# A change to a kernel

A Trainium2 kernel in raw Bass. Each change is traced through the code before it is run; then its result is given, and at the end why.

## The inputs

From the reference program:

~~~python
kernel_name = 'mk_vit_tower_cls_d2_tok_img1024_r4_d69e80'
~~~

The reference program's inputs, by name, type and shape:

~~~text
x: float32 [8, 512, 256, 4]
cls_tok: float32 [1, 1, 256]
L0_tok_weight: float32 [256, 4]
L0_tok_weighted_sum: float32 [256, 256]
L0_attn_sf_w: float32 [256, 256]
L0_attn_sf_b: float32 [256]
L0_attn_mask: float32 [256, 256]
L0_attn_wq: float32 [256, 256]
L0_attn_bq: float32 [256]
L0_attn_wk: float32 [256, 256]
L0_attn_bk: float32 [256]
L0_attn_wv: float32 [256, 256]
L0_attn_bv: float32 [256]
L0_attn_wo: float32 [256, 256]
L0_attn_bo: float32 [256]
L0_attn_ff1_w: float32 [1024, 256]
L0_attn_ff1_b: float32 [1024]
L0_attn_ff2_w: float32 [256, 1024]
L0_attn_ff2_b: float32 [256]
L0_attn_g1: float32 [256]
L0_attn_b1: float32 [256]
L0_attn_g2: float32 [256]
L0_attn_b2: float32 [256]
L0_attn_g3: float32 [256]
L0_attn_b3: float32 [256]
L0_ffn_w_gate: float32 [704, 256]
L0_ffn_w_up: float32 [704, 256]
L0_ffn_w_down: float32 [256, 704]
L1_attn_w_in: float32 [1024, 256]
L1_attn_b_in: float32 [1024]
L1_attn_w_conv: float32 [512, 1, 4]
L1_attn_b_conv: float32 [512]
L1_attn_w_xproj: float32 [32, 512]
L1_attn_w_dt: float32 [16, 512]
L1_attn_b_dt: float32 [16]
L1_attn_w_out: float32 [256, 512]
L1_ffn_W_qkv: float32 [256, 768]
L1_ffn_b_qkv: float32 [768]
L1_ffn_W_gate: float32 [256, 8]
L1_ffn_b_gate: float32 [8]
L1_ffn_W_experts: float32 [8, 256, 256]
L1_ffn_b_experts: float32 [8, 256]
~~~

## The kernel

This version passes the check below. Parts that the changes do not touch are left out, as marked.

~~~python
import concourse.bass as bass
from concourse import mybir
from contextlib import ExitStack
import numpy as np
FP32 = mybir.dt.float32
BF16 = mybir.dt.bfloat16
U32 = mybir.dt.uint32
ALU = mybir.AluOpType
ACT = mybir.ActivationFunctionType
AX = mybir.AxisListType.X
P = 128
B, S, D, DP1 = 8, 512, 256, 4
KD = D // P
# ... lines 14 to 16 left out
BLK = 16
DI, DS, DC = 2 * D, 16, 4
E = 8
TB = S // P
NT = 1 + B * TB
TOK = NT * P
EPS = 1e-5
COLS, _at = {}, 0
for _name, _n in (("g1", 2), ("b1", 2), ("g2", 2), ("b2", 2), ("g3", 2), ("b3", 2), ("bq", 2), ("bk", 2),
                  ("ff1_b", 8), ("b_in", 4), ("b_conv", 4), ("w_conv", 16), ("bq1", 2), ("bk1", 2)):
    COLS[_name] = (_at, _n)
    _at += _n
NCOLS = _at
def tiles():
    for s in range(NT):
        yield s, s % 2, s // 2
# ... lines 33 to 43 left out
def past(eng, sem, value):
    if not isinstance(value, int) or value > 0:
        eng.wait_ge(sem, value)
class Chain:
    def __init__(self, eng, sem, base=0):
        self.eng, self.sem, self.base, self.n = eng, sem, base, 0
    def did(self, ins):
        ins.then_inc(self.sem, 1)
        self.n += 1
    def wait(self):
        self.eng.wait_ge(self.sem, self.base + self.n)
    def link(self, ins):
        self.did(ins)
        self.wait()
# ... lines 58 to 61 left out
    def sb(self, name, shape, dt=FP32):
        return self.ctx.enter_context(self.nc.sbuf_tensor(f"{self.name}_{name}", shape, dt))
    def sem(self, name):
        self.used.append(self.nc.alloc_semaphore(f"{self.name}_{name}"))
        return self.used[-1]
# ... lines 67 to 78 left out
def col(env, name, k=0):
    a, n = COLS[name]
    return env.cols[:, a + k:a + k + 1]
class Ahead:
    def __init__(self, region, sem):
        self.region, self.sem, self.at, self.loads = region, sem, 0, []
# ... lines 85 to 108 left out
        for dst, src in self.loads:
            sp.dma_start(dst, src).then_inc(self.sem, 16)
    def wait(self, eng):
        eng.wait_ge(self.sem, 16 * len(self.loads))
# ... lines 113 to 117 left out
        s_in = a.sem("in")
# ... lines 119 to 143 left out
    ps = env.ps
# ... lines 145 to 151 left out
        bias = a.sb("bias", [P, D])
# ... lines 153 to 155 left out
        zT = a.sb("zT", [P, 2, D])
        st = a.sb("st", [P, 6])
        mv = a.sb("mv", [P, 2, 2])
        rs = a.sb("rs", [P, 2, 2])
        t1 = a.sb("t1", [P, 4])
        s_w, s_fold, s_bias, s_wr, s_bc = (a.sem(n) for n in ("w", "fold", "bias", "wr", "bc"))
        s_xin = a.sems("xin", 4)
        s_tok0 = a.sem("tok0")
        s_tok, s_h, s_stat, s_rs, s_x0, s_x0b, s_z, s_T, s_zT, s_sf, s_x, c_dve, c_pool = (
            a.sem(n) for n in ("tok", "h", "stat", "rs", "x0", "x0b", "z", "T", "zT", "sf", "x", "c_dve", "c_pool"))
# ... lines 166 to 228 left out
            def take_zT(s, u):
                act.wait_ge(s_T, s + 1)
                if known(s) >= 2:
                    act.wait_ge(s_sf, s - 1)
                nc.scalar.copy(zT[:, u, :], ps[:, 2 + u, 0:D]).then_inc(s_zT, 1)
# ... lines 234 to 296 left out
        self.nc, self.env = nc, env
        self.st = a.sb("st", [P, 2, 6])
        self.mv = a.sb("mv", [P, 2, 2])
        self.rs = a.sb("rs", [P, 2])
        self.ve = a.sb("ve", [P, 2])
        self.z = a.sb("z", [P, 2, D])
        self.s_stat, self.s_rs, self.s_z, self.c_dve, self.c_pool = (
            a.sem(n) for n in ("stat", "rs", "z", "c_ln", "c_rs"))
    def on_pool(self, pool, s, u):
        nc, env = self.nc, self.env
        pool.wait_ge(self.s_stat, s + 1)
        if known(s) >= 2:
            pool.wait_ge(self.s_z, s - 1)
        nc.gpsimd.tensor_tensor(self.ve[:, u:u + 1], self.mv[:, u, 1:2], env.eps[:, :], ALU.add).then_inc(self.c_pool, 1)
        pool.wait_ge(self.c_pool, s + 1)
        nc.gpsimd.tensor_tensor(self.rs[:, u:u + 1], self.ve[:, u:u + 1], env.mhalf[:, :], ALU.pow).then_inc(self.s_rs, 1)
    def stats(self, dve, src, s, u):
        nc, env = self.nc, self.env
        nc.vector.bn_stats(self.st[:, u, :], src).then_inc(self.c_dve, 1)
        dve.wait_ge(self.c_dve, s + 1)
        nc.vector.memset(env.gap[0:1, :], 0.0)
        nc.vector.bn_aggr(self.mv[:, u, :], self.st[:, u, :]).then_inc(self.s_stat, 1)
    def apply(self, dve, src, s, u, s_T):
        dve.wait_ge(self.s_rs, s + 1)
        if known(s) >= 2:
            dve.wait_ge(s_T, s - 1)
        self.nc.vector.tensor_scalar(self.z[:, u, :], src, self.mv[:, u, 0:1], self.rs[:, u:u + 1],
                                     ALU.subtract, ALU.mult).then_inc(self.s_z, 1)
QK_W = 4 * P
SLOTS = 6
# ... lines 327 to 334 left out
def load_stacks(sp, io, m, b, qs, ks, sem, runs=RUNS):
    for at, n in runs:
        rows = slice(0, 2 * HD * n, 2) if at == 0 else slice(2 * HD * (at - 3) + 1, 2 * HD * (at - 3 + n), 2)
        for dst, slot in ((qs, 0), (ks, SLOTS - n)):
# ... lines 339 to 343 left out
    ps = env.ps
# ... lines 345 to 350 left out
        zT = a.sb("zT", [P, 2, D])
# ... lines 352 to 354 left out
        ln = Norm(nc, env, a)
        s_rep, s_pb, s_bias, s_fold, s_kbd = (a.sem(n) for n in ("rep", "pb", "bias", "fold", "kbd"))
        s_T, s_zT, s_qk, s_v, s_qkf, s_p0, s_rest, s_p1, s_p2, s_va, s_c, s_cls = (
            a.sem(n) for n in ("T", "zT", "qk", "v", "qkf", "p0", "rest", "p1", "p2", "va", "c", "cls"))
# ... lines 359 to 439 left out
            def project(s, u):
                pe.wait_ge(s_zT, s + 1)
                if known(s) >= 2:
                    pe.wait_ge(s_qkf, s - 1)
                for m in range(4):
                    for k in range(KD):
                        last = nc.tensor.matmul(ps[:, 2 + u, m * P:(m + 1) * P],
                                                wqk[m // 2][:, k, (m % 2) * P:(m % 2 + 1) * P],
                                                zT[:, u, k * P:(k + 1) * P], start=(k == 0), stop=(k == KD - 1))
                last.then_inc(s_qk, 1)
                if known(s) >= 2:
                    pe.wait_ge(s_va, s - 1)
                for k in range(KD):
                    last = nc.tensor.matmul(ps[:, 4 + u, 0:D], zT[:, u, k * P:(k + 1) * P], wv[:, k, :],
                                            start=(k == 0), stop=(k == KD - 1))
                last.then_inc(s_v, 1)
# ... lines 456 to 480 left out
            def take_zT(s, u):
                act.wait_ge(s_T, s + 1)
                if known(s) >= 2:
                    act.wait_ge(s_v, s - 1)
                nc.scalar.copy(zT[:, u, :], ps[:, u, 0:D]).then_inc(s_zT, 1)
# ... lines 486 to 620 left out
    def load_stacks(self, sp, io, b, runs=RUNS):
# ... lines 622 to 632 left out
        self.first = Half(self.area, 0, self.s_stacks[0], self.s_values[0])
# ... lines 634 to 654 left out
    ps = env.ps
# ... lines 656 to 670 left out
        s_pv, s_ctxs, s_t, s_o, c_dve = (a.sem(n) for n in ("pv", "ctxs", "t", "o", "c_dve"))
# ... lines 672 to 731 left out
            def turn(n):
                pe.wait_ge(s_ctxs, n + 1)
                past(pe, s_o, n)
                for t in range(TB):
                    last = nc.tensor.transpose(ps[:, 6, t * P:(t + 1) * P], ctx[:, n % 2, t * P:(t + 1) * P],
                                               env.ident[:, :])
                last.then_inc(s_t, 1)
# ... lines 739 to 832 left out
KI = 6
# ... lines 834 to 838 left out
        nb = val.shape[-1] // BLK
        self.ch, self.val, self.spacing = ch, val, spacing
# ... lines 841 to 845 left out
        q.ch.did(nc.vector.tensor_reduce(q.top, q.x_blocks, AX, ALU.max, apply_absolute_value=True))
# ... lines 847 to 867 left out
    for q, sem in zip(rows, done):
# ... lines 869 to 871 left out
class Rounder:
    def __init__(self, ch, x, val, spacing, gap, small):
        def blocks(v):
            return v.rearrange("p (n k) -> p n k", k=BLK)
        nb = val.shape[-1] // BLK
        self.ch, self.val, self.spacing, self.gap = ch, val, spacing, gap
# ... lines 878 to 883 left out
        q.ch.did(nc.vector.tensor_reduce(q.top, q.x_blocks, AX, ALU.max, apply_absolute_value=True))
# ... lines 885 to 893 left out
    for q, sem in zip(rows, masked):
# ... lines 895 to 897 left out
    for q, (sem, value) in zip(rows, gaps):
        dve.wait_ge(sem, value)
        q.ch.did(nc.vector.scalar_tensor_tensor(q.val, q.gap, MAGIC, q.val, ALU.add, ALU.add))
    for q, sem in zip(rows, done):
# ... lines 902 to 904 left out
def pass_mlp(nc, env, io):
    a = Area(nc, "mlp", owes=env.owed)
    ps = env.ps
    KF = FF // P
    T_O, T_Z, X2, FA, FB, F2 = range(6)
    with a.ctx:
# ... lines 911 to 914 left out
        zT = a.sb("zT", [P, D])
# ... lines 916 to 922 left out
        ln = Norm(nc, env, a)
        s_b1, s_b1c, s_g, s_os = (a.sem(n) for n in ("b1s", "b1c", "g", "os"))
        s_A, s_oT, s_xb, s_B, s_x2, s_C, s_zT, s_fa, s_fb, s_ra, s_rb, s_F2, s_hx, s_h, c_pool = (
# ... lines 926 to 931 left out
        def _(pe):
# ... lines 933 to 945 left out
            def project(s):
                pe.wait_ge(s_oT, s + 1)
                past(pe, s_x2, s)
                for k in range(KD):
                    last = nc.tensor.matmul(ps[:, X2, 0:D], oT[:, k * P:(k + 1) * P], wo[:, k, :],
                                            start=(k == 0), stop=(k == KD - 1))
                last.then_inc(s_B, 1)
# ... lines 953 to 1024 left out
        def _(dve):
# ... lines 1026 to 1039 left out
            def add_h(s):
                dve.wait_ge(s_F2, s + 1)
                dve.wait_ge(s_hx, s + 1)
                nc.vector.tensor_tensor(env.h[:, s, :], ps[:, F2, 0:D], env.h[:, s, :], ALU.add).then_inc(s_h, 1)
            def round_weights(n):
                if isinstance(n, int) and n == 0:
                    fp4.wait(dve)
# ... lines 1047 to 1052 left out
            for s, u, n in tiles():
# ... lines 1054 to 1056 left out
                dve.wait_ge(s_xb, s + 1)
# ... lines 1058 to 1067 left out
def pass_fp4(nc, env, io):
    a = Area(nc, "fp4", owed=env.owed)
    ps = env.ps
    GW = I4 // 2
    T_Z, G0, U0, T_H, DN = 0, 1, 3, 5, 7
    with a.ctx:
# ... lines 1074 to 1080 left out
        nm = a.sb("nm", [P, 2])
        nb = a.sb("nb", [P, 2])
        minus = a.sb("minus", [P, 2])
# ... lines 1084 to 1087 left out
        zq = a.sb("zq", [P, D])
        zT = a.sb("zT", [P, D])
        sg, hh, hgap, zgap = (env.o[:, n * KI:(n + 1) * KI, :].rearrange("p k d -> p (k d)")[:, 0:2 * f]
                              .rearrange("p (u f) -> p u f", u=2) for n, f in enumerate((I4, I4, I4, D)))
# ... lines 1092 to 1097 stand in the diff
                               "c_z", "c_h"))
        s_rs, s_z, s_zm, s_hm, s_zg, s_hg, c_rs, s_minus, s_free = (
            a.sem(n) for n in ("rsd", "zn", "zm", "hm", "zg", "hg", "c_rsd", "minus", "free"))
        block = a.block()
        @block.sync
        def _(sp):
            env.ahead["ssm"].start(sp)
# ... lines 1105 to 1109 left out
            for i in range(3):
                sp.dma_start(runs[:, i * n:(i + 1) * n, :], zero.to_broadcast([P, n, BLANK * D])).then_inc(env.s_blank_z, 16)
        @block.tensor
        def _(pe):
            for n in range(3):
                past(pe, s_wc, n - 1)
                for b in range(KI):
                    for k in range(KD):
                        src = pre.wn[n][:, b, k * P:(k + 1) * P] if n < 2 else pre.wn[n][:, k, b * P:(b + 1) * P]
# ... lines 1119 to 1122 left out
            def turn_z(s):
# ... lines 1124 to 1127 left out
                last.then_inc(s_T, 1)
            def gate_up(s, part):
                if part == 0:
                    pe.wait_ge(s_zT, s + 1)
# ... lines 1132 to 1163 left out
        def _(act):
            for n in range(3):
                act.wait_ge(s_wT, n + 1)
                for k in range(KD):
                    if n < 2:
                        dst = (wg, wu)[n][:, k, :].rearrange("p (b t) -> p b t", t=P)
                    else:
                        dst = wd[:, :, k * P:(k + 1) * P]
                    src = ps[:, 3 * (n % 2):3 * (n % 2) + 3, :].rearrange("p c (b k t) -> p (c b) k t", k=KD, t=P)[:, :, k, :]
                    last = nc.scalar.copy(dst, src)
                last.then_inc(s_wc, 1)
            def take_hT(s):
# ... lines 1176 to 1178 left out
                nc.scalar.copy(hT[:, 4:KI, :], ps[:, T_H + 1, 0:2 * P].rearrange("p (k t) -> p k t", t=P)).then_inc(s_hT, 1)
            def apply(s, u):
                act.wait_ge(s_rs, s + 1)
                past(act, s_zr, s - 1)
                nc.scalar.activation(z[:, u, :], env.h[:, s, :], ACT.Identity, bias=nb[:, u:u + 1],
                                     scale=ln.rs[:, u:u + 1]).then_inc(s_z, 1)
            def gaps_h(s, u):
                act.wait_ge(s_hm, s + 1)
                nc.scalar.activation(hgap[:, u, :], hsp[:, u, :], ACT.Relu, bias=minus[:, 0:1], scale=MAGIC).then_inc(s_hg, 1)
            def gaps_z(s, u):
                act.wait_ge(s_zm, s + 1)
                nc.scalar.activation(zgap[:, u, :], zsp[:, u, :], ACT.Relu, bias=minus[:, 0:1], scale=MAGIC).then_inc(s_zg, 1)
            def silu(s, u):
                past(act, s_hh, 2 * s - 2)
                for i in range(2):
                    act.wait_ge(s_gu, 4 * s + i + 1)
                    c = i * GW
                    nc.scalar.activation(sg[:, u, c:c + GW], ps[:, G0 + i, 0:GW], ACT.Silu).then_inc(s_sg, 1)
            act.wait_ge(s_minus, 1)
            apply(0, 0)
            for s, u, n in tiles():
# ... lines 1200 to 1202 left out
                if known(s) >= 1:
                    silu(s - 1, 1 - u)
                if known(s) < NT - 1:
                    apply(s + 1, 1 - u)
                act.wait_ge(s_T, s + 1)
                past(act, s_gu, 4 * s)
# ... lines 1209 to 1214 stand in the diff
                take_hT(s)
        @block.gpsimd
        def _(pool):
            def blocks(v):
                return v.rearrange("p (n k) -> p n k", k=BLK)
            def statistics(s, u):
                pool.wait_ge(ln.s_stat, s + 1)
                past(pool, s_z, s - 1)
                pool.wait_ge(s_minus, 1)
                nc.gpsimd.tensor_tensor(ln.ve[:, u:u + 1], ln.mv[:, u, 1:2], env.eps[:, :], ALU.add)
                nc.gpsimd.tensor_tensor(nm[:, u:u + 1], ln.mv[:, u, 0:1], minus[:, 1:2], ALU.mult).then_inc(c_rs, 1)
                pool.wait_ge(c_rs, 2 * s + 1)
                nc.gpsimd.tensor_tensor(ln.rs[:, u:u + 1], ln.ve[:, u:u + 1], env.mhalf[:, :], ALU.pow).then_inc(c_rs, 1)
                pool.wait_ge(c_rs, 2 * s + 2)
                nc.gpsimd.tensor_tensor(nb[:, u:u + 1], nm[:, u:u + 1], ln.rs[:, u:u + 1], ALU.mult).then_inc(s_rs, 1)
            def scale(s, u, rounded, val, small, free, out, done):
                pool.wait_ge(rounded, s + 1)
                past(pool, free, s)
                nb = val.shape[-1] // BLK
                nc.gpsimd.tensor_tensor(blocks(out), blocks(val[:, u, :]),
                                        small[:, u, 1, :].rearrange("p (n a) -> p n a", a=1).to_broadcast([P, nb, BLK]),
                                        ALU.mult).then_inc(done, 1)
            def scale_z(s, u):
# ... lines 1238 to 1247 stand in the diff
            for s in range(NT - 3, NT):
                scale_h(s, s % 2)
        @block.vector
        def _(dve):
            nc.vector.memset(env.x[:, 0:BLANK, :], 0.0).then_inc(s_blank, 1)
            nc.vector.memset(hq[:, I4:IP], 0.0)
            nc.vector.memset(minus[:, 0:1], -MAGIC)
            nc.vector.memset(minus[:, 1:2], -1.0).then_inc(s_minus, 1)
            def row_z(s, u):
                dve.wait_ge(s_z, s + 1)
# ... lines 1258 to 1270 left out
            def add_h(s):
                dve.wait_ge(s_dn, s + 1)
                nc.vector.tensor_tensor(env.h[:, s, :], ps[:, DN, 0:D], env.h[:, s, :], ALU.add).then_inc(s_h, 1)
            ln.stats(dve, env.h[:, 0, :], 0, 0)
            for s, u, n in tiles():
                if known(s) < NT - 1:
                    if known(s) >= 1:
                        dve.wait_ge(s_rs, s)
                    ln.stats(dve, env.h[:, s + 1, :], s + 1, 1 - u)
# ... lines 1280 to 1282 left out
                normalize_blocks(nc, qs, masked)
                if known(s) >= 2:
                    product(s - 2, u)
# ... lines 1286 to 1291 stand in the diff
                if s < NT - 1:
                    product(s + 1, (s + 1) % 2)
                snap_blocks(dve, nc, row, ((s_hg, s + 1),), (s_hr,))
                add_h(s - 1)
            add_h(NT - 1)
# ... lines 1297 to 1513 stand in the diff
ROUTE = E + E + NT + E * E + NSLOT
GC = E + 2 * NH
BLANK = 5
# ... lines 1517 to 1523 left out
def pass_experts(nc, env, io):
    a = Area(nc, "moe", owed=env.owed)
    ps = env.ps
    T_Z, V, CN, GT = 0, 2, 3, 5
# ... lines 1528 to 1534 left out
    with a.ctx:
# ... lines 1536 to 1553 left out
        zT = a.sb("zT", [P, 4, D])
# ... lines 1555 to 1573 left out
        after = room.rearrange("p a t -> p (a t)")[0:1, 0:2 * NSLOT * E].rearrange("p (n j e) -> p n j e", n=2, e=E)
# ... lines 1575 to 1586 left out
        st = a.sb("st", [P, 2, 2, 6])
        mv = a.sb("mv", [P, 2, 2, 2])
        rs = a.sb("rs", [P, 2, 2])
        ve = a.sb("ve", [P, 2, 2])
        nm = a.sb("nm", [P, 2, 2])
        no = a.sb("no", [P, 1])
        warm = a.sb("warm", [P, 1])
        bias_4 = a.sb("bias_4", [P, 4])
        s_u, s_e, s_l, s_m, s_a, s_ys, s_y0, s_h0, s_mm, s_h, c_dve = (
            a.sem(n) for n in ("u", "e", "l", "m", "a", "ysc", "y0s", "h0", "mm", "h", "c_dve"))
        s_fold, s_kq, s_kq0, s_in, s_wT, s_wTs, s_M, s_wg, s_bc, s_q0 = (
            a.sem(n) for n in ("fold", "kqs", "kq0", "in", "wTp", "wTs", "M", "wgs", "bcs", "q0"))
        s_stat, s_rs, s_z, c_ln, c_rs = (a.sem(n) for n in ("stat", "rss", "zs_", "c_ln", "c_rs"))
        s_T, s_zT, s_g, s_mx, s_ex, s_qk, s_v, s_p0, s_rest, s_p1, s_p2, s_va = (
            a.sem(n) for n in ("T", "zTs", "gs", "mx", "exs", "qk", "vs", "p0", "rests", "p1", "p2", "va"))
# ... lines 1602 to 1672 left out
        def _(pe):
# ... lines 1674 to 1698 left out
            def gate(s):
                pe.wait_ge(s_zT, s + 1)
                past(pe, s_chosen, s)
                past(pe, s_place, s - 1)
                if s == 1:
                    pe.wait_ge(s_wg, KD)
                    pe.wait_ge(s_bc, 1)
                b, width = (0, E) if s == 0 else ((s - 1) // TB, GC)
                for k in range(KD):
                    last = nc.tensor.matmul(ps[:, GT, 0:width], zT[:, s % 4, k * P:(k + 1) * P], wgc[:, k, b, 0:width],
                                            start=(k == 0), stop=(k == KD - 1), skip_group_check=True)
                last.then_inc(s_g, 1)
# ... lines 1711 to 1752 left out
            def totals(s):
                for j in range(2):
                    last = nc.tensor.matmul(ps[:, CN, 0:E], tri[:, 1, :], chosen[:, s % 3, j, :], start=False, stop=False,
                                            skip_group_check=True)
# ... lines 1757 to 1797 left out
            def turn(j):
                pe.wait_ge(s_zs[j % NY], 16 * (j // NY + 1))
                past(pe, s_dz, j - 1)
                for k in range(KD):
                    last = nc.tensor.transpose(ps[:, D_T[j % 2], k * P:(k + 1) * P], zs[j % NY][:, k * P:(k + 1) * P],
                                               env.ident[:, :])
                last.then_inc(s_dT, 1)
# ... lines 1805 to 1854 left out
            def take_zT(s):
                act.wait_ge(s_T, s + 1)
                past(act, s_qk, s - 4)
                past(act, s_v, s - 3)
                nc.scalar.copy(zT[:, s % 4, :], ps[:, T_Z, 0:D]).then_inc(s_zT, 1)
# ... lines 1860 to 1994 left out
            def stats(p):
                u = (p + 1) % 2
                dve.wait_ge(*((s_h, p + 1) if p >= 0 else (s_h0, 1)))
                past(dve, s_rs, p)
                for i, s in enumerate(members(p)):
                    last = nc.vector.bn_stats(st[:, u, i, :], env.h[:, s, :])
                last.then_inc(c_ln, 1)
                dve.wait_ge(c_ln, p + 2)
                nc.vector.memset(env.gap[0:1, :], 0.0)
                for i, s in enumerate(members(p)):
                    last = nc.vector.bn_aggr(mv[:, u, i, :], st[:, u, i, :])
                last.then_inc(s_stat, 1)
# ... lines 2007 to 2144 left out
        rows = HD * SLOTS + 3
# ... lines 2146 to 2195 left out
    def turn(self, k):
        return (self.s - k) // 4 if self.i is None else self.i + (self.s - k) // 4
# ... lines 2198 to 2200 left out
def pass_attend(nc, env, io):
    a = Area(nc, "attend", owes=env.keep.used)
    ps = env.ps
    R = HD * SLOTS
    CR, KR, NR = 72, 96, 104
    SPLIT = slice(KR, NR + HALF)
    GROUPS = ((0, 3), (32, 2), (64, 1))
    RING = 3
    SC, MX, CTX, MISC = 0, RING, 2 * RING, 2 * RING + 1
# ... lines 2210 to 2360 left out
            def turn(group, parity, before, count):
                pe.wait_ge(s_ctxs, group + 1)
                past(pe, before, count)
                for t in range(TB):
                    last = nc.tensor.transpose(ps[:, MISC, t * P:(t + 1) * P], ctx[:, parity, t * P:(t + 1) * P],
                                               env.ident[:, :])
                last.then_inc(s_t, 1)
# ... lines 2368 to 2669 left out
        env = Lasting()
        env.keep, env.owed = keep, []
        env.h = keep.sb("h", [P, NT, D])
        env.x = keep.sb("x", [P, NT, D])
        env.o = keep.sb("o", [P, NT, D])
        env.ident = keep.sb("ident", [P, P])
        env.cols = keep.sb("cols", [P, NCOLS])
        env.ones = keep.sb("ones", [P, P])
        env.mhalf = keep.sb("mhalf", [P, 1])
        env.eps = keep.sb("eps", [P, 1])
        env.qk0 = keep.sb("qk0", [P, 4, B])
        env.kbd = keep.sb("kbd", [P, KD, NH])
        env.head_mask = keep.sb("head_mask", [P, KD, NH])
        env.gap = keep.sb("gap", [P, 1])
        env.ps = keep.ctx.enter_context(nc.psum_tensor("ps", [P, 8, 512], FP32))
        env.gap_pool = keep.sb("gap_pool", [P, 1])
        env.first_mx = keep.sb("first_mx", [P, 2, TB, HALF])
# ... lines 2687 to 2690 left out
        env.take_wait_dve, env.take_wait_pool = take_wait_dve, take_wait_pool
        env.early = [keep.sb("early0", [P, 6400]), keep.sb("early1", [P, 5400])]
        env.ahead = {}
# ... lines 2694 to 2704 left out
        w.w_in, w.w_pr, w.b_z = w.matrix(io["w_inT"]), w.matrix(io["w_prT"]), w.rows(io["b_z"])
# ... lines 2706 to 2718 left out
        env.pos = env.early[0][:, at:at + 2 * NT].bitcast(U32).rearrange("p (s j) -> p s j", j=2)
        env.gates = env.early[0][:, at + 2 * NT:at + 4 * NT].rearrange("p (s j) -> p s j", j=2)
        env.heads = Heads(env, keep)
        env.cs = env.early[1][:, env.heads.end:env.heads.end + (NT - 1) * GC].rearrange("p (n c) -> p n c", c=GC)
        env.s_blank, env.s_blank_z, env.s_last, env.s_late = (
            keep.sem(n) for n in ("blank", "blank_z", "last", "late"))
        env.planes = env.x.rearrange("p n d -> p (n d)")[:, BLANK * D:BLANK * D + 5 * SEQ].rearrange("p (n t) -> p n t", n=5)
# ... lines 2726 to 2735 left out
def kernel(**inputs):
# ... lines 2737 to 2742 left out
    def cols(v):
# ... lines 2744 to 2748 left out
    sent = {
# ... lines 2750 to 2757 left out
        "wqT": by_element(i["L0_attn_wq"].T),
        "wkT": by_element(i["L0_attn_wk"].T),
        "wvT": i["L0_attn_wv"].T,
        "bv": row("L0_attn_bv"),
        "woT": i["L0_attn_wo"].T,
        "bo": row("L0_attn_bo"),
        "ff1T": i["L0_attn_ff1_w"].T,
        "ff2T": i["L0_attn_ff2_w"].T,
        "ff2_b": row("L0_attn_ff2_b"),
# ... lines 2767 to 2775 stand in the diff
        "W_qkv": _np.concatenate([by_element(i["L1_ffn_W_qkv"][:, 0:D]), by_element(i["L1_ffn_W_qkv"][:, D:2 * D]),
                                  i["L1_ffn_W_qkv"][:, 2 * D:]], axis=1),
        "W_gate": i["L1_ffn_W_gate"],
# ... lines 2779 to 2781 left out
        "b_v1": i["L1_ffn_b_qkv"][2 * D:].reshape(1, -1),
        "route": _np.concatenate([CAP * _np.arange(E), _np.arange(E), P * _np.arange(NT),
                                  _np.tril(_np.ones((E, E))).reshape(-1), _np.arange(NSLOT)]).reshape(1, -1).astype(_np.float32),
# ... lines 2785 to 2796 left out
    arrays, io = {}, {}
# ... lines 2798 to 2800 left out
        io[name] = nc.dram_tensor(f"in_{name}", a.shape, _mybir.dt.from_np(a.dtype), kind="ExternalInput").ap()
# ... lines 2802 to 2806 left out
def scratch(nc, io):
    io["qk_parts"] = nc.dram_tensor("qk_parts", (2, SLOTS, P, NT, P), BF16, kind="Internal").ap()
    io["v_all"] = nc.dram_tensor("v_all", (NT, P, NH * (HD + 1)), FP32, kind="Internal").ap()
    io["ssm"] = nc.dram_tensor("ssm", (5, B * DS, 1), FP32, kind="Internal").ap()
# ... lines 2811 to 2815 left out
~~~

## The check

Each version is built for the chip and then run in the instruction-level simulator with its race detector on. The run must end, and the outputs must be finite and agree with the reference within bounds. A version can fail by a data race, a semaphore race, a deadlock, NaN or inf, wrong values, a read of memory that it has not written, or a refusal by the build. The simulator fills memory that was never written with NaN and refuses most reads of bytes that still belong to an earlier tile. The race detector takes semaphore waits and drains, with what follows from them, as order. Queue order serves between TensorE's matmuls and transposes, except in the row-tile case below; on another engine it does not order a compute instruction's write after an earlier compute instruction's read, whatever the distance. It also counts as data races, when nothing orders them, two engines on one PSUM bank and 32-partition quadrant, reads included; two matmuls from different row tiles of one tiling mode into one bank and quadrant; and two Pool instructions in which different Q7 cores both read or both write the same 16 partitions, the cores being counted from each operand's start partition. A wait on an engine's compute instruction covers its earlier compute instructions. Most reads of SBUF or PSUM bytes last written under another tensor's name are refused, padding included.

## Change 1, to the kernel above

~~~diff
--- before.py
+++ after.py
@@ -1092,6 +1092,11 @@
         hq = a.sb("hq", [P, IP])
         hT = a.sb("hT", [P, KI, P])
         ln = Norm(nc, env, a)
+        first = env.o[:, 4 * KI:4 * KI + FIRST, :]
+        f_st = a.sb("f_st", [P, FIRST, 6])
+        f_mv = a.sb("f_mv", [P, FIRST, 2])
+        f_rs, f_ve, f_nb = (a.sb(n, [P, FIRST]) for n in ("f_rs", "f_ve", "f_nb"))
+        s_fbn, s_fstat, s_frs, c_first = (a.sem(n) for n in ("fbn", "fstat", "frs", "c_first"))
         s_wT, s_wc, s_blank = (a.sem(n) for n in ("wT", "wc", "blank"))
         s_zq, s_T, s_zT, s_gu, s_sg, s_hh, s_hq, s_TH, s_hT, s_dn, s_h, s_zr, s_hr, c_z, c_h = (
             a.sem(n) for n in ("zq", "T", "zTs", "gu", "sgs", "hhs", "hqs", "TH", "hTs", "dn", "hs", "zr", "hr",
@@ -1209,6 +1214,12 @@
                 nc.scalar.copy(zT[:, :], ps[:, T_Z, 0:D]).then_inc(s_zT, 1)
                 if known(s) >= 3:
                     take_hT(s - 3)
+                if 0 <= s - FIRST_AT - FIRST - 2 < FIRST:
+                    i = s - FIRST_AT - FIRST - 2
+                    if i == 0:
+                        act.wait_ge(s_frs, 1)
+                    nc.scalar.activation(first[:, i, :], env.h[:, i, :], ACT.Identity, bias=f_nb[:, i:i + 1],
+                                         scale=f_rs[:, i:i + 1])
             silu(NT - 1, (NT - 1) % 2)
             for s in range(NT - 3, NT):
                 gaps_h(s, s % 2)
@@ -1238,10 +1249,19 @@
                 scale(s, u, s_zr, zv, z_small, s_T, zq[:, :], s_zq)
             def scale_h(s, u):
                 scale(s, u, s_hr, hv, h_small, s_TH, hq[:, 0:I4], s_hq)
+            def first_statistics():
+                ch = Chain(pool, c_first)
+                pool.wait_ge(s_fstat, 1)
+                ch.did(nc.gpsimd.tensor_tensor(f_ve[:, :], f_mv[:, :, 1], env.eps[:, :].to_broadcast([P, FIRST]), ALU.add))
+                ch.link(nc.gpsimd.tensor_tensor(f_nb[:, :], f_mv[:, :, 0], minus[:, 1:2].to_broadcast([P, FIRST]), ALU.mult))
+                ch.link(nc.gpsimd.tensor_tensor(f_rs[:, :], f_ve[:, :], env.mhalf[:, :].to_broadcast([P, FIRST]), ALU.pow))
+                nc.gpsimd.tensor_tensor(f_nb[:, :], f_nb[:, :], f_rs[:, :], ALU.mult).then_inc(s_frs, 1)
             statistics(0, 0)
             for s, u, n in tiles():
                 if known(s) < NT - 1:
                     statistics(s + 1, 1 - u)
+                if s == FIRST_AT + FIRST + 1:
+                    first_statistics()
                 scale_z(s, u)
                 if known(s) >= 3:
                     scale_h(s - 3, 1 - u)
@@ -1286,6 +1306,15 @@
                 snap_blocks(dve, nc, qs, gaps, done)
                 if known(s) >= 4:
                     add_h(s - 4)
+                if 0 <= s - FIRST_AT < FIRST:
+                    dve.wait_ge(s_h, s - FIRST_AT + 1)
+                    nc.vector.bn_stats(f_st[:, s - FIRST_AT, :], env.h[:, s - FIRST_AT, :]).then_inc(s_fbn, 1)
+                if s == FIRST_AT + FIRST:
+                    dve.wait_ge(s_fbn, FIRST)
+                    nc.vector.memset(env.gap[0:1, :], 0.0)
+                    for i in range(FIRST):
+                        last = nc.vector.bn_aggr(f_mv[:, i, :], f_st[:, i, :])
+                    last.then_inc(s_fstat, 1)
             for s in range(NT - 3, NT):
                 row = (row_h(s, s % 2),)
                 normalize_blocks(nc, row, (s_hm,))
@@ -1297,217 +1326,283 @@
 MI = DI // P
 SEQ = 1 + S
 A_IN, B_IN, DT_IN, X_IN, Z_IN = range(5)
+FIRST, FIRST_AT = 1 + TB, 12
+ZW, PW = 2 * DS, 4 * DS
 def pass_ssm_in(nc, env, io):
     a = Area(nc, "ssm", owes=env.owed)
     ps = env.ps
     X0, Z16, T0, PR = 0, 4, 5, 7
     H = DC - 1
+    ZT, PT = P // ZW, P // PW
+    GT = MI * B
+    LAG = 2
     with a.ctx:
         pre = env.ahead["ssm"]
         w_in, w_pr, b_z = pre.w_in, pre.w_pr, pre.b_z
-        zT = a.sb("zT", [P, KD, S])
+        first = env.o[:, 4 * KI:4 * KI + FIRST, :]
+        zT0 = a.sb("zT0", [P, KD, B])
+        zT = a.sb("zT", [P, 2, KD, S])
         xb = a.sb("xb", [P, MI, H + S])
         cv = a.sb("cv", [P, MI, S])
+        xs0 = a.sb("xs0", [P, MI, B])
         xs = a.sb("xs", [P, MI, S])
-        z16 = a.sb("z16", [DS, S])
-        pr = a.sb("pr", [3 * DS, S])
-        ln = Norm(nc, env, a)
-        s_xb, s_T, s_zT, s_in, s_zin, s_z16, s_cv, s_xs, s_pr, s_prs, c_dve = (
-            a.sem(n) for n in ("xb", "T", "zTs", "in", "zin", "z16s", "cvs", "xss", "prs", "prc", "c_dve"))
-        s_oz, s_op, s_ox, s_o0, s_xb0 = (a.sem(n) for n in ("oz", "op", "ox", "o0", "xb0"))
+        z0 = a.sb("z0", [ZW, B])
+        z16 = a.sb("z16", [P, P])
+        pr0 = a.sb("pr0", [PW, B])
+        pr = a.sb("pr", [P, S // PT])
+        b_tap = a.sb("b_tap", [P, MI])
+        b_cls = a.sb("b_cls", [P, MI])
+        warm = a.sb("warm", [P, 1])
+        st = a.sb("st", [P, 2, 6])
+        mv = a.sb("mv", [P, 3, 2])
+        rs, ve, nm, nb = (a.sb(n, [P, 3]) for n in ("rs", "ve", "nm", "nb"))
+        minus = a.sb("minus", [P, 1])
+        z = a.sb("z", [P, 3, D])
+        s_bias, s_bn, s_stat, c_rs, s_rs, s_z, s_T, s_zT = (
+            a.sem(n) for n in ("bias", "bn", "stat", "c_rs", "rs", "z", "T", "zTs"))
+        s_in, s_zin, s_xb, s_tap, s_z16, s_cv, s_xs, s_st, s_prs, c_dve = (
+            a.sem(n) for n in ("in", "zin", "xb", "tap", "z16s", "cvs", "xss", "sts", "prc", "c_dve"))
+        s_oz, s_op, s_ox, s_o0 = (a.sem(n) for n in ("oz", "op", "ox", "o0"))
         block = a.block()
-        def width(b):
-            return B if isinstance(b, int) and b == -1 else S
+        def token(x, c):
+            return x.rearrange("n (b a) -> n b a", a=1), io["ssm"][c].rearrange("(b n) t -> n b t", n=DS)
         @block.sync
         def _(sp):
             env.ahead["moe"].start(sp)
+            def first_token():
+                sp.wait_ge(s_z16, 1)
+                src, dst = token(z0[0:DS, :], Z_IN)
+                sp.dma_start(dst, src, allow_slow_non_contiguous=True).then_inc(s_o0, 16)
+                sp.wait_ge(s_xs, MI)
+                src, dst = token(xs0[0:DS, 0, :], X_IN)
+                sp.dma_start(dst, src, allow_slow_non_contiguous=True).then_inc(s_o0, 16)
+                sp.wait_ge(s_prs, 1)
+                for c in range(3):
+                    src, dst = token(pr0[DS * c:DS * (c + 1), :], c)
+                    sp.dma_start(dst, src, allow_slow_non_contiguous=True).then_inc(s_o0, 16)
             def batch(b):
-                n = b + 2
-                w = width(b)
-                if isinstance(b, int) and b == -1:
-                    def time(c):
-                        return io["ssm"][c].rearrange("(b n) t -> n b t", n=DS)
-                    sp.wait_ge(s_z16, 1)
-                    sp.dma_start(time(Z_IN), z16[:, 0:w].rearrange("n (b a) -> n b a", a=1), allow_slow_non_contiguous=True).then_inc(s_oz, 16)
-                    sp.wait_ge(s_xs, MI)
-                    sp.dma_start(time(X_IN), xs[0:DS, 0, 0:w].rearrange("n (b a) -> n b a", a=1), allow_slow_non_contiguous=True).then_inc(s_ox, 16)
-                    sp.wait_ge(s_prs, 1)
+                rows = slice(b * DS, (b + 1) * DS)
+                sp.wait_ge(s_z16, b + 2)
+                for j in range(ZT):
+                    sp.dma_start(env.planes[rows, Z_IN, 1 + P * j:1 + P * (j + 1)], z16[ZW * j:ZW * j + DS, :]).then_inc(s_oz, 16)
+                sp.wait_ge(s_xs, MI * (b + 1) + 1)
+                sp.dma_start(env.planes[rows, X_IN, 1:SEQ], xs[0:DS, 0, :]).then_inc(s_ox, 16)
+                sp.wait_ge(s_prs, b + 2)
+                n = S // PT
+                for j in range(PT):
                     for c in range(3):
-                        sp.dma_start(time(c), pr[DS * c:DS * (c + 1), 0:w].rearrange("n (b a) -> n b a", a=1),
-                                     allow_slow_non_contiguous=True)\
-                            .then_inc(s_o0, 16)
-                    return
-                rows = slice(b * DS, (b + 1) * DS)
-                sp.wait_ge(s_z16, n)
-                sp.dma_start(env.planes[rows, Z_IN, 1:SEQ], z16[:, :]).then_inc(s_oz, 16)
-                sp.wait_ge(s_xs, MI * n)
-                sp.dma_start(env.planes[rows, X_IN, 1:SEQ], xs[0:DS, 0, :]).then_inc(s_ox, 16)
-                sp.wait_ge(s_prs, n)
-                for c in range(3):
-                    sp.dma_start(env.planes[rows, c, 1:SEQ], pr[DS * c:DS * (c + 1), :]).then_inc(s_op, 16)
-            batch(-1)
-            sp.wait_ge(s_o0, 48)
-            sp.wait_ge(s_oz, 16)
-            sp.wait_ge(s_ox, 16)
+                        sp.dma_start(env.planes[rows, c, 1 + n * j:1 + n * (j + 1)],
+                                     pr[PW * j + DS * c:PW * j + DS * (c + 1), :]).then_inc(s_op, 16)
+            first_token()
+            batch(0)
+            sp.wait_ge(s_o0, 80)
             sp.dma_start(env.planes[:, :, 0:1], io["ssm"].rearrange("c r t -> r c t"), allow_slow_non_contiguous=True).then_inc(s_o0, 16)
-            for b in range(B):
+            for b in range(1, B):
                 batch(b)
-            sp.wait_ge(s_o0, 64)
-            sp.wait_ge(s_oz, 16 * (B + 1))
-            sp.wait_ge(s_ox, 16 * (B + 1))
-            sp.wait_ge(s_op, 48 * B)
+            sp.wait_ge(s_o0, 96)
+            sp.wait_ge(s_oz, 16 * ZT * B)
+            sp.wait_ge(s_ox, 16 * B)
+            sp.wait_ge(s_op, 48 * PT * B)
         @block.tensor
         def _(pe):
             pre.wait(pe)
-            def turn(b):
-                w = width(b)
-                for t in range(1 if w == B else TB):
-                    s = 0 if w == B else 1 + TB * b + t
-                    bank = T0 if w == B else T0 + (1 + t) % 2
-                    pe.wait_ge(ln.s_z, s + 1)
-                    past(pe, s_zT, s - 1)
-                    for k in range(KD):
-                        last = nc.tensor.transpose(ps[:, bank, k * P:(k + 1) * P],
-                                                   ln.z[:, 0 if w == B else (1 + t) % 2, k * P:(k + 1) * P], env.ident[:, :])
-                    last.then_inc(s_T, 1)
-            def project(b):
-                n = b + 1
-                w = width(b)
-                pe.wait_ge(s_zT, 1 if w == B else 1 + TB * (b + 1))
-                for m in range(MI):
-                    past(pe, s_xb, MI * (n - 1) + m + 1)
-                    for k in range(KD):
-                        last = nc.tensor.matmul(ps[:, X0 + m, 0:w], w_in[:, k, m * P:(m + 1) * P], zT[:, k, 0:w],
-                                                start=(k == 0), stop=(k == KD - 1))
-                    last.then_inc(s_in, 1)
-                past(pe, s_z16, n)
+            def turn(s):
+                if s >= FIRST:
+                    pe.wait_ge(s_z, s - FIRST + 1)
+                past(pe, s_zT, s - 1)
+                src = first[:, s, :] if s < FIRST else z[:, s % 3, :]
                 for k in range(KD):
-                    last = nc.tensor.matmul(ps[0:DS, Z16, 0:w], w_in[:, k, DI:DI + DS], zT[:, k, 0:w],
+                    last = nc.tensor.transpose(ps[:, T0 + s % 2, k * P:(k + 1) * P], src[:, k * P:(k + 1) * P], env.ident[:, :])
+                last.then_inc(s_T, 1)
+            def first_project(m):
+                if m == 0:
+                    pe.wait_ge(s_zT, 1)
+                for k in range(KD):
+                    last = nc.tensor.matmul(ps[:, X0 + m, 0:B], w_in[:, k, m * P:(m + 1) * P], zT0[:, k, :],
+                                            start=(k == 0), stop=(k == KD - 1))
+                last.then_inc(s_in, 1)
+            def first_gate():
+                for k in range(KD):
+                    last = nc.tensor.matmul(ps[0:ZW, Z16, 0:B], w_in[:, k, DI:DI + ZW], zT0[:, k, :],
                                             start=(k == 0), stop=(k == KD - 1))
                 last.then_inc(s_zin, 1)
-            def states(b):
-                n = b + 1
-                w = width(b)
-                past(pe, s_prs, n)
+            def first_states():
+                pe.wait_ge(s_xs, MI)
                 for m in range(MI):
-                    pe.wait_ge(s_xs, MI * n + m + 1)
-                    last = nc.tensor.matmul(ps[0:3 * DS, PR, 0:w], w_pr[:, m, :], xs[:, m, 0:w],
-                                            start=(m == 0), stop=(m == MI - 1))
-                last.then_inc(s_pr, 1)
-            turn(-1)
-            project(-1)
-            states(-1)
+                    last = nc.tensor.matmul(ps[0:PW, PR, 0:B], w_pr[:, m, :], xs0[:, m, :], start=(m == 0), stop=(m == MI - 1))
+                last.then_inc(s_st, MI)
+            def project(g):
+                b, m = g // MI, g % MI
+                if m == 0:
+                    pe.wait_ge(s_zT, 1 + TB * (b + 1))
+                pe.wait_ge(*((s_xs, m + 1) if b == 0 else (s_tap, g - MI + 1)))
+                for k in range(KD):
+                    last = nc.tensor.matmul(ps[:, X0 + m, :], w_in[:, k, m * P:(m + 1) * P], zT[:, b % 2, k, :],
+                                            start=(k == 0), stop=(k == KD - 1))
+                last.then_inc(s_in, 1)
+            def gate(b):
+                pe.wait_ge(s_z16, b + 1)
+                for k in range(KD):
+                    for j in range(ZT):
+                        last = nc.tensor.matmul(ps[ZW * j:ZW * (j + 1), Z16, 0:P], w_in[:, k, DI:DI + ZW],
+                                                zT[:, b % 2, k, P * j:P * (j + 1)], start=(k == 0), stop=(k == KD - 1),
+                                                skip_group_check=True, tile_position=(0, ZW * j))
+                last.then_inc(s_zin, 1)
+            def states(g):
+                b, m = g // MI, g % MI
+                if m == 0:
+                    pe.wait_ge(s_prs, b + 1)
+                pe.wait_ge(s_xs, MI + g + 1)
+                n = S // PT
+                for j in range(PT):
+                    last = nc.tensor.matmul(ps[PW * j:PW * (j + 1), PR, 0:n], w_pr[:, m, :], xs[:, m, n * j:n * (j + 1)],
+                                            start=(m == 0), stop=(m == MI - 1), skip_group_check=True, tile_position=(0, PW * j))
+                last.then_inc(s_st, 1)
             turn(0)
-            project(0)
-            with pe.Fori(1, B) as b:
-                turn(b)
-                project(b)
-                states(b - 1)
-            states(B - 1)
+            turn(1)
+            for m in range(MI):
+                first_project(m)
+                if m + 2 < FIRST:
+                    turn(m + 2)
+            first_gate()
+            for g in range(GT):
+                if g == 1:
+                    first_states()
+                project(g)
+                if FIRST <= g + 6 < NT:
+                    turn(g + 6)
+                if g == 0:
+                    turn(FIRST)
+                if g % MI == 1:
+                    gate(g // MI)
+                if g >= LAG:
+                    states(g - LAG)
+            for g in range(GT - LAG, GT):
+                states(g)
         @block.scalar
         def _(act):
             pre.wait(act)
-            def take_zT(b):
-                n = b + 1
-                w = width(b)
-                for t in range(1 if w == B else TB):
-                    s = 0 if w == B else 1 + TB * b + t
-                    bank = T0 if w == B else T0 + (1 + t) % 2
-                    act.wait_ge(s_T, s + 1)
-                    if t == 0:
-                        past(act, s_zin, n)
-                    nc.scalar.copy(zT[:, :, t * P:(t + 1) * P], ps[:, bank, 0:D].rearrange("p (k t) -> p k t", k=KD))\
-                        .then_inc(s_zT, 1)
-            def take_in(b):
-                n = b + 1
-                w = width(b)
-                for m in range(MI):
-                    act.wait_ge(s_in, MI * n + m + 1)
-                    past(act, s_cv, MI * (n - 1) + m + 1)
-                    nc.scalar.activation(xb[:, m, H:H + w], ps[:, X0 + m, 0:w], ACT.Identity,
-                                         bias=col(env, "b_in", m)).then_inc(s_xb, 1)
-                act.wait_ge(s_zin, n + 1)
-                past(act, s_oz, 16 * n)
-                nc.scalar.activation(z16[:, 0:w], ps[0:DS, Z16, 0:w], ACT.Identity, bias=b_z[:, :]).then_inc(s_z16, 1)
-            def silu(b):
-                n = b + 1
-                w = width(b)
-                for m in range(MI):
-                    act.wait_ge(s_cv, MI * n + m + 1)
-                    if m == 0:
-                        past(act, s_pr, n)
-                        past(act, s_ox, 16 * n)
-                    nc.scalar.activation(xs[:, m, 0:w], cv[:, m, 0:w], ACT.Silu, bias=col(env, "b_conv", m)).then_inc(s_xs, 1)
-            def states(b):
-                n = b + 1
-                w = width(b)
-                act.wait_ge(s_pr, n + 1)
-                past(act, s_op, 48 * (n - 1))
-                nc.scalar.copy(pr[:, 0:w], ps[0:3 * DS, PR, 0:w]).then_inc(s_prs, 1)
-            take_zT(-1)
-            take_in(-1)
-            silu(-1)
-            states(-1)
-            act.wait_ge(s_o0, 48)
-            act.wait_ge(s_xb0, 1)
+            def take_zT(s):
+                act.wait_ge(s_T, s + 1)
+                b, t = (s - 1) // TB, (s - 1) % TB
+                if b >= 2:
+                    act.wait_ge(s_in, MI * (b - 1) + MI)
+                    act.wait_ge(s_zin, b)
+                dst, n = (zT0[:, :, :], B) if s == 0 else (zT[:, b % 2, :, t * P:(t + 1) * P], P)
+                nc.scalar.copy(dst, ps[:, T0 + s % 2, 0:D].rearrange("p (k t) -> p k t", k=KD)[:, :, 0:n]).then_inc(s_zT, 1)
+            def apply(s):
+                n = s - FIRST
+                act.wait_ge(s_rs, n + 1)
+                past(act, s_T, s - 2)
+                nc.scalar.activation(z[:, s % 3, :], env.h[:, s, :], ACT.Identity, bias=nb[:, s % 3:s % 3 + 1],
+                                     scale=rs[:, s % 3:s % 3 + 1]).then_inc(s_z, 1)
+            def last_tap(m):
+                return col(env, "w_conv", DC * m + DC - 1)
+            def first_in(m):
+                act.wait_ge(s_in, m + 1)
+                nc.scalar.activation(xb[:, m, H - 1:H], ps[:, X0 + m, 0:1], ACT.Identity, bias=col(env, "b_in", m)).then_inc(s_xb, 1)
+                if m == 0:
+                    act.wait_ge(s_bias, 2)
+                nc.scalar.activation(xs0[:, m, :], ps[:, X0 + m, 0:B], ACT.Silu, bias=b_cls[:, m:m + 1], scale=last_tap(m))\
+                    .then_inc(s_xs, 1)
+            def take_in(g):
+                m = g % MI
+                act.wait_ge(s_in, MI + g + 1)
+                past(act, s_cv, g - MI + 1)
+                nc.scalar.activation(xb[:, m, H:H + S], ps[:, X0 + m, :], ACT.Identity, bias=col(env, "b_in", m)).then_inc(s_xb, 1)
+                past(act, s_xs, MI + g - MI + 1 if g >= MI else 0)
+                nc.scalar.activation(cv[:, m, :], ps[:, X0 + m, :], ACT.Identity, bias=b_tap[:, m:m + 1], scale=last_tap(m))\
+                    .then_inc(s_tap, 1)
+            def take_gate(b):
+                act.wait_ge(s_zin, b + 2)
+                past(act, s_oz, 16 * ZT * b)
+                nc.scalar.activation(z16[:, :], ps[:, Z16, 0:P], ACT.Identity, bias=b_z).then_inc(s_z16, 1)
+            def silu(g):
+                b, m = g // MI, g % MI
+                act.wait_ge(s_cv, g + 1)
+                past(act, s_st, MI + g - MI + 1 if g >= MI else 0)
+                if m == 0:
+                    past(act, s_ox, 16 * b)
+                nc.scalar.activation(xs[:, m, :], cv[:, m, :], ACT.Silu, bias=col(env, "b_conv", m)).then_inc(s_xs, 1)
+            def take_states(b):
+                act.wait_ge(s_st, MI * (b + 2))
+                past(act, s_op, 48 * PT * b)
+                nc.scalar.copy(pr[:, :], ps[:, PR, 0:S // PT]).then_inc(s_prs, 1)
             take_zT(0)
-            take_in(0)
-            with act.Fori(1, B) as b:
-                take_zT(b)
-                silu(b - 1)
-                take_in(b)
-                states(b - 1)
-            silu(B - 1)
-            states(B - 1)
+            take_zT(1)
+            take_zT(2)
+            for m in range(MI):
+                first_in(m)
+                if m + 3 < FIRST:
+                    take_zT(m + 3)
+            act.wait_ge(s_zin, 1)
+            nc.scalar.activation(z0[:, :], ps[0:ZW, Z16, 0:B], ACT.Identity, bias=b_z[0:ZW, :]).then_inc(s_z16, 1)
+            apply(FIRST)
+            apply(FIRST + 1)
+            for g in range(GT + LAG):
+                if g >= LAG:
+                    silu(g - LAG)
+                if g >= LAG + MI and (g - LAG) % MI == 0:
+                    take_states((g - LAG) // MI - 1)
+                if g < GT:
+                    if FIRST <= g + 5 < NT:
+                        take_zT(g + 5)
+                    if FIRST + 2 <= g + 7 < NT:
+                        apply(g + 7)
+                    take_in(g)
+                if g == 1:
+                    act.wait_ge(s_st, MI)
+                    nc.scalar.copy(pr0[:, :], ps[0:PW, PR, 0:B]).then_inc(s_prs, 1)
+                if g % MI == 2 and g < GT:
+                    take_gate(g // MI)
+            nc.scalar.activation(warm[:, :], env.eps[:, :], ACT.Exp)
+            take_states(B - 1)
         @block.gpsimd
         def _(pool):
-            for s, u, n in tiles():
-                ln.on_pool(pool, s, u)
+            for s in range(FIRST, NT):
+                n, u = s - FIRST, s % 3
+                ch = Chain(pool, c_rs, 2 * n)
+                pool.wait_ge(s_stat, n + 1)
+                past(pool, s_z, n - 2)
+                nc.gpsimd.tensor_tensor(ve[:, u:u + 1], mv[:, u, 1:2], env.eps[:, :], ALU.add)
+                ch.link(nc.gpsimd.tensor_tensor(nm[:, u:u + 1], mv[:, u, 0:1], minus[:, :], ALU.mult))
+                ch.link(nc.gpsimd.tensor_tensor(rs[:, u:u + 1], ve[:, u:u + 1], env.mhalf[:, :], ALU.pow))
+                nc.gpsimd.tensor_tensor(nb[:, u:u + 1], nm[:, u:u + 1], rs[:, u:u + 1], ALU.mult).then_inc(s_rs, 1)
         @block.vector
         def _(dve):
-            def norm(b):
-                if isinstance(b, int) and b == -1:
-                    ln.stats(dve, env.h[:, 0, :], 0, 0)
-                    ln.apply(dve, env.h[:, 0, :], 0, 0, s_T)
-                    return
-                for t in range(TB + 1):
-                    s = 1 + TB * b + t
-                    if t < TB:
-                        ln.stats(dve, env.h[:, s, :], s, (1 + t) % 2)
-                    if t:
-                        ln.apply(dve, env.h[:, s - 1, :], s - 1, t % 2, s_T)
-            def convolve(b):
-                n = b + 1
-                w = width(b)
-                for m in range(MI):
-                    ch = Chain(dve, c_dve, 4 + (DC - 1) * (MI * (n - 1) + m)) if w == S else None
-                    dve.wait_ge(s_xb, MI * n + m + 1)
-                    past(dve, s_xs, MI * (n - 1) + m + 1)
-                    wc = [col(env, "w_conv", DC * m + j) for j in range(DC)]
-                    if w == B:
-                        nc.vector.tensor_scalar(cv[:, m, 0:w], xb[:, m, H:H + w], wc[DC - 1], None, ALU.mult).then_inc(s_cv, 1)
-                        continue
-                    ch.link(nc.vector.tensor_scalar(cv[:, m, :], xb[:, m, 0:S], wc[0], None, ALU.mult))
-                    for j in range(1, DC):
-                        ins = nc.vector.scalar_tensor_tensor(cv[:, m, :], xb[:, m, j:j + S], wc[j], cv[:, m, :],
-                                                             ALU.mult, ALU.add)
-                        if j < DC - 1:
-                            ch.link(ins)
-                        else:
-                            ins.then_inc(s_cv, 1)
+            def stats(s):
+                n = s - FIRST
+                nc.vector.bn_stats(st[:, s % 2, :], env.h[:, s, :]).then_inc(s_bn, 1)
+                dve.wait_ge(s_bn, n + 1)
+                past(dve, s_rs, n - 2)
+                nc.vector.memset(env.gap[0:1, :], 0.0)
+                nc.vector.bn_aggr(mv[:, s % 3, :], st[:, s % 2, :]).then_inc(s_stat, 1)
+            def convolve(g):
+                m = g % MI
+                ch = Chain(dve, c_dve, (DC - 2) * g)
+                dve.wait_ge(s_tap, g + 1)
+                if g < MI:
+                    dve.wait_ge(s_xb, MI + g + 1)
+                for j in range(DC - 1):
+                    ins = nc.vector.scalar_tensor_tensor(cv[:, m, :], xb[:, m, j:j + S], col(env, "w_conv", DC * m + j), cv[:, m, :],
+                                                         ALU.mult, ALU.add)
+                    if j < DC - 2:
+                        ch.link(ins)
+                    else:
+                        ins.then_inc(s_cv, 1)
+            taps = env.cols[:, COLS["w_conv"][0]:COLS["w_conv"][0] + MI * DC].rearrange("p (m j) -> p m j", j=DC)
+            b_in, b_conv = (env.cols[:, COLS[n][0]:COLS[n][0] + MI] for n in ("b_in", "b_conv"))
             nc.vector.memset(xb[:, :, 0:H - 1], 0.0)
-            norm(-1)
-            convolve(-1)
-            ch = Chain(dve, c_dve)
-            for m in range(MI):
-                ch.did(nc.vector.tensor_copy(xb[:, m, H - 1:H], xb[:, m, H:H + 1]))
-            ch.wait()
-            dve.sem_inc(s_xb0, 1)
-            norm(0)
-            with dve.Fori(1, B) as b:
-                norm(b)
-                convolve(b - 1)
-            convolve(B - 1)
+            nc.vector.memset(minus[:, :], -1.0)
+            nc.vector.tensor_tensor(b_tap[:, :], b_in, taps[:, :, DC - 1], ALU.mult).then_inc(s_bias, 1)
+            dve.wait_ge(s_bias, 1)
+            nc.vector.tensor_tensor(b_cls[:, :], b_tap[:, :], b_conv, ALU.add).then_inc(s_bias, 1)
+            for s in range(FIRST, FIRST + 3):
+                stats(s)
+            for g in range(GT):
+                convolve(g)
+                if g + FIRST + 3 < NT:
+                    stats(g + FIRST + 3)
 CAP = (NT + 1) * P
 NSLOT = 2 * NT + E - 1
 ROWS = E * CAP + NSLOT * P
@@ -2767,9 +2862,9 @@
         "w_gate": _np.pad(i["L0_ffn_w_gate"], ((0, IP - I4), (0, 0))),
         "w_up": _np.pad(i["L0_ffn_w_up"], ((0, IP - I4), (0, 0))),
         "w_down": _np.pad(i["L0_ffn_w_down"], ((0, 0), (0, IP - I4))),
-        "w_inT": i["L1_attn_w_in"][:DI + DS].T,
-        "b_z": i["L1_attn_b_in"][DI:DI + DS].reshape(DS, 1),
-        "w_prT": _np.concatenate([i["L1_attn_w_xproj"], i["L1_attn_w_dt"]]).T,
+        "w_inT": i["L1_attn_w_in"][:DI + ZW].T,
+        "b_z": _np.tile(i["L1_attn_b_in"][DI:DI + ZW], P // ZW).reshape(P, 1),
+        "w_prT": _np.pad(_np.concatenate([i["L1_attn_w_xproj"], i["L1_attn_w_dt"]]), ((0, PW - 3 * DS), (0, 0))).T,
         "b_dt": _np.tile(i["L1_attn_b_dt"], B).reshape(P, 1),
         "w_outT": _np.tile(i["L1_attn_w_out"][:, :DS].T, (B, 1)),
         "group": _np.kron(_np.eye(B, dtype=_np.float32), _np.ones((DS, 1), _np.float32)),
~~~

### Trace

1. Hunks in order.
 - fp4 declarations: `first` is `env.o[:, 24:29, :]`; new `f_st`, `f_mv`, `f_rs`, `f_ve`, `f_nb`; semaphores `s_fbn`, `s_fstat`, `s_frs`, `c_first`.
 - fp4 ScalarE: at s = 19..23 writes `first[:, 0..4, :]` from `env.h`.
 - fp4 Pool: `first_statistics()` at s = 18.
 - fp4 VectorE: `bn_stats` at s = 12..16, five `bn_aggr` at s = 17.
 - `pass_ssm_in` rewritten: banks X0..X0+3 (0..3), Z16 (4), T0 and T0+1 (5, 6), PR (7). `zT` has two buffers, `z` has three, dynamic loops become static, gate and state matmuls use column tiles.
 - Host inputs: `w_inT` takes 544 rows before the transpose, `b_z` becomes 128 rows, `w_prT` has 64 columns.

2. Constants: MI = 4, TB = 4, NT = 33, FIRST = 5, ZT = 4, PT = 2, GT = 32, LAG = 2. `sg, hh, hgap, zgap` use `env.o` tiles 0..23, so 24..28 is disjoint from them. The fp4 declarations that are left out could also use `env.o`; nothing printed does.

3. fp4 statistics. Is `env.h[:, i, :]` final when read? At s = 12 VectorE has issued `add_h(8)`, and `dve.wait_ge(s_h, 1)` asks only for tile 0. At s = 16 it asks for 5, already issued. `dve.wait_ge(s_fbn, FIRST)` precedes `bn_aggr`, and the last one raises `s_fstat`. Pool waits for `s_fstat`. Its chain has count 2 before `f_rs` is computed and 3 before the in-place `f_nb` product, which raises `s_frs`. ScalarE waits for `s_frs` at s = 19. Every read has its producer's wait. All Pool operands are SBUF. The Pool wait at s = 18 is for VectorE's s = 17, an earlier trip, so no cycle shows in the printed lines.

4. ssm prologue, TensorE. `turn(0)` and `turn(1)` need no `s_zT`. `first_project(0)` needs `s_zT` 1. Then `turn(2)`, `turn(3)`, `turn(4)` follow projects 0, 1, 2 and need `s_zT` 1, 2, 3. After them `s_T` = 5. ScalarE does `take_zT(0..2)`, then `first_in(0)`, `take_zT(3)`, `first_in(1)`, `take_zT(4)`, `first_in(2)`, `first_in(3)`. `take_zT(2)` needs `turn(2)`, which needs only `take_zT(0)`. No cycle. ScalarE then copies `z0` and issues `apply(5)`, `apply(6)`.

5. Main loop, trip g = 0 on TensorE. `project(0)` waits `s_zT` >= 5 and `s_xs` >= 1; both come. The next lines are `if FIRST <= g + 6 < NT: turn(g + 6)` and then `if g == 0: turn(FIRST)`. At g = 0 the first condition is 5 <= 6 < 33, so `turn(6)` is issued, then `turn(5)`. Is that order harmless? `turn(6)` waits `s_z` >= 2 and `s_zT` >= 5, writes bank 5 + 0 = 5, and raises `s_T` from 5 to 6. `turn(5)` waits `s_z` >= 1 and `s_zT` >= 4, writes bank 5 + 1 = 6, and raises `s_T` to 7.

6. The reader. ScalarE at g = 0 runs `take_zT(5)`: `act.wait_ge(s_T, s + 1)` is `s_T` >= 6. It then copies from `ps[:, T0 + s % 2, ...]`, bank 6. The sixth increment belongs to `turn(6)`, whose data is in bank 5. So the wait can pass before `turn(5)` has written bank 6.
 Does another wait order them? b = 1 for s = 5, so the `if b >= 2` waits are skipped. Earlier ScalarE waits concern `s_zin` >= 1, `s_rs` and `s_T` >= 3 or 4. None names `turn(5)`.
 Does TensorE wait for the copy instead? `turn(5)` asks only for `s_zT` >= 4, which is `take_zT(3)`; `take_zT(5)` raises it to 6. Neither direction is ordered. Matmuls complete in program order, as the Trainium skill's TensorE page states, but that puts `turn(5)` after the increment that releases the reader.

7. Consequence: a TensorE write and a ScalarE read of bank 6, all quadrants, the same bytes, unordered. The Trainium skill's PSUM page makes a PE write against a ScalarE access to one bank and quadrant a collision. The copy may also take the older `turn(3)` data. `take_zT(6)` waits `s_T` >= 7, which covers both turns, and from g = 1 `turn(7)` onwards the counts match again. One trip is affected, on every build.

8. Remaining ssm counts. `take_zT(9)` has b = 2 and waits `s_in` >= 8, which is the first token's 4 plus projects 0..3, and `s_zin` >= 2: `first_gate` and `gate(0)`. `project(4)` waits `s_tap` >= 1, the second reader of bank 0. For `take_in(4)`, `s_cv` >= 1 frees `xb` and `s_xs` >= 5 frees `cv`. These agree.

9. `convolve(g)` uses chain base 2g with two links, then `s_cv`. The last tap is folded into `cv` by ScalarE with `b_tap` = b_in * w3, so w3(x + b_in) is kept. The leading `memset` of `xb` is covered by the later wait on `s_bias`, and columns 0..1 do not overlap ScalarE's column 2.

10. Column tiles. Gate outputs start at partitions 0, 32, 64, 96; state outputs at 0 and 64 with 64 columns. They are distinct quadrants, so each `start` clears only its own bits. `gate(b)` waits `s_z16` >= b + 1, and `states` waits `s_prs` >= b + 1. `take_states(0)` at g = 6 needs `s_st` >= 8: four from `first_states`, four from states 0..3. `states(3)` is issued at TensorE g = 5 after `silu(3)` at ScalarE g = 5. No cycle.

11. Stores. `s_o0` reaches 80 after five first-token DMAs, then 96. `z16` is rewritten after `s_oz` >= 64b, `pr` after `s_op` >= 96b. Both are full counts. The `early` region space cannot be totalled, since its offsets are left out; the weight columns grow by 32 + 64 words per partition.

12. Weighing. The only fault found is step 6, and it holds on every schedule, because no wait relates `take_zT(5)` to `turn(5)`. Stale data could give wrong values too, but the unordered access to bank 6 comes first. A build refusal from the unseen region offsets remains a small possibility. The forecast is a data race on PSUM bank 6 between the `turn(FIRST)` transpose and ScalarE's `take_zT(5)`.

Verdict before the run: it fails with a data race (chance of passing: 4 in 100).

### Result

The version failed with a data race.

~~~text
PsumBankConflict: PSUM bank conflict (core 0): Activation READ(ps) and the earlier PE WRITE(ps) both use PSUM bank 6, partitions 0-31, and nothing orders them: the earlier instruction is PE instruction #3842 and engine Activation is only synchronized with PE instructions through #3840.
Prior Instruction I-15205 :  PE Matmult out=[dt.float32@ps_set+3200:[[4096, 128], [1, 128]]] in=[dt.float32@keep_ident_set:[[128, 128], [1, 128]], dt.float32@ssm_z_set+640:[[768, 128], [1, 128]]] start_tensor_calc=True stop_tensor_calc=True is_transpose=True tile_size=(128, 128) tile_position=(0, 0)  update:S[ssm_T]++1
Current Instruction I-15626 : ACT TensorCopy wait:S[ssm_T]>=6 out=[dt.float32@ssm_zT_set+1024:[[2048, 128], [512, 2], [1, 128]]] in=[dt.float32@ps_set+3072:[[4096, 128], [1, 256]]]  update:S[ssm_zTs]++1
~~~

## Trying a fix

Step 6 found it. PE instruction #3842 reads `ssm_z_set+640`, slot 2, so it is `turn(5)` writing bank 6. `S[ssm_T]>=6` reaches only #3840, the end of `turn(6)`. Swapping the two calls makes the counts follow tile order.

~~~diff
--- before.py
+++ after.py
@@ -1470,8 +1470,8 @@
                     first_states()
                 project(g)
+                if g == 0:
+                    turn(FIRST)
                 if FIRST <= g + 6 < NT:
                     turn(g + 6)
-                if g == 0:
-                    turn(FIRST)
                 if g % MI == 1:
                     gate(g // MI)
~~~

With `turn(5)` first, its increment is the sixth, so `take_zT(5)` reads bank 6 after the write, and `apply(8)`, which waits for `s_T` 6, gets the right tile too. Both turns' `s_z` values come from applies before ScalarE's loop, and their `s_zT` values from earlier copies, so no cycle appears. Counts and space are unchanged. The main risk is a later fault that the race hid, in the stores or a following pass. Chance of passing: 88 in 100.

The patched version passed the check.

The run confirms that the swap closes the race; the patched version was not run on a chip. The patch cures the fault: the sixth `s_T` increment now belongs to tile 5. It adds no wait and gives up no part of the change. Calling `turn(FIRST)` after `first_gate()`, before the loop, would also serve. `apply(8)` was safe before the swap as well: `take_zT(6)`, ahead of it on ScalarE, waits for `s_T` >= 7, which covers both turns.

## Why change 1 failed

A wait on a counting semaphore that one engine's compute instructions raise covers the increments in issue order, whichever tile raised them; that follows from the code's `s_T`, and the check's PSUM bank rule makes the uncovered pair a race. Before the change the turns were issued in tile order, so `s_T` >= s + 1 always named tile s.

A chip would be exposed too: a copy racing the write collides, and one that ran before it would take old data (not run).

The trace in hindsight. The forecast was right. Steps 5 and 6 decided it. One statement in step 6 is false: "Earlier ScalarE waits concern `s_zin` >= 1, `s_rs` and `s_T` >= 3 or 4". ScalarE also waits `s_T` >= 1 and 2, `s_T` >= 5 in `take_zT(4)`, `s_in` >= 1 to 4 and `s_bias` >= 2. None reaches `turn(5)`, so the conclusion holds. Steps 2 and 11 left doubts on unprinted declarations and region offsets; the build got past them, and the patched version passed with them.

To carry over. When a change hoists or special-cases one item of a sequence counted by a single semaphore that one engine's compute instructions raise by 1 each, list the increments in issue order and check that the item which a reader needs is among the first n, where n is the count that the reader waits for.
